# Start-up reordering: image loads and transposes ahead of weight preparation, threshold and filter work moved into the step before the first product, with PSUM banks reassigned

A Trainium2 kernel in raw Bass, reviewed for correctness before it was run.

## The reference

~~~python
import numpy as np
import jax
import jax.numpy as jnp
def _softmax(x, axis=-1):
    return jax.nn.softmax(x, axis=axis)
def _gelu(x):
    return jax.nn.gelu(x, approximate=True)
def _silu(x):
    return jax.nn.silu(x)
def _sigmoid(x):
    return jax.nn.sigmoid(x)
def _layernorm(x, axis=-1, eps=1e-5):
    m = jnp.mean(x, axis=axis, keepdims=True)
    v = jnp.var(x, axis=axis, keepdims=True)
    return (x - m) / jnp.sqrt(v + eps)
def _scatter_add(tgt, idx, src, axis=0):
    return tgt.at[idx].add(src)
def _segment_sum(src, seg, n):
    return jax.ops.segment_sum(src, seg, n)
kernel_name = 'mk_conv_preact_d1_conv_nhwc256_26b083'
def setup_inputs(seed: int = 0):
    np.random.seed(seed)
    _w = jnp.asarray
    def _rec_inputs():
        import jax
        import jax.numpy as jnp
        _gk = jax.random.key(seed)
        x = -0.0003957 + 1 * jax.random.normal(jax.random.fold_in(_gk, 1), (16, 56, 56, 256), jnp.float32)
        return x
    x = _rec_inputs()
    def _L0_conv_setup():
        import jax, jax.numpy as jnp
        import numpy as np
        def _threshold(w):
            return 0.7 * jnp.mean(jnp.abs(w))
        def _compute_alpha(w):
            t = _threshold(w)
            kept = jnp.where(w > t, w, 0.0) + jnp.where(w < -t, w, 0.0)
            kept_abs = jnp.abs(kept)
            n = jnp.sum((kept_abs > 0).astype(w.dtype))
            return jnp.sum(kept_abs) / n
        def _ternary(w):
            t = _threshold(w)
            return jnp.sign(jnp.sign(w + t) + jnp.sign(w - t))
        key = jax.random.key(seed)
        k1, k2 = jax.random.split(key)
        x = jax.random.normal(k1, (16, 56, 56, 256), dtype=jnp.float32)
        W = jax.random.normal(k2, (3, 3, 256, 256), dtype=jnp.float32) * 0.02
        b = jnp.zeros((256,), dtype=jnp.float32)
        return {'x': x, 'W': W, 'b': b}
    _L0_conv_all = _L0_conv_setup()
    _L0_conv_in = {k: v for k, v in _L0_conv_all.items() if k in ('W', 'b', )}
    del _L0_conv_all
    return {
        "x": x,
        "L0_conv_W": _L0_conv_in["W"],
        "L0_conv_b": _L0_conv_in["b"],
    }
def reference(x, L0_conv_W, L0_conv_b):
    import jax
    import jax.numpy as jnp
    def _L0_conv_ref(x, W, b):
        import jax, jax.numpy as jnp
        import numpy as np
        def _threshold(w):
            return 0.7 * jnp.mean(jnp.abs(w))
        def _compute_alpha(w):
            t = _threshold(w)
            kept = jnp.where(w > t, w, 0.0) + jnp.where(w < -t, w, 0.0)
            kept_abs = jnp.abs(kept)
            n = jnp.sum((kept_abs > 0).astype(w.dtype))
            return jnp.sum(kept_abs) / n
        def _ternary(w):
            t = _threshold(w)
            return jnp.sign(jnp.sign(w + t) + jnp.sign(w - t))
        alpha = _compute_alpha(W)
        w_q = alpha * _ternary(W)
        y = jax.lax.conv_general_dilated(x, w_q, window_strides=(1, 1), padding='SAME', dimension_numbers=('NHWC', 'HWIO', 'NHWC'))
        return jax.nn.relu(y + b)
    def _gn(v, G=32, eps=1e-5):
        B_, H_, W_, C_ = v.shape
        g = v.reshape(B_, H_, W_, G, C_ // G)
        m = jnp.mean(g, axis=(1, 2, 4), keepdims=True)
        s = jnp.var(g, axis=(1, 2, 4), keepdims=True)
        return ((g - m) / jnp.sqrt(s + eps)).reshape(v.shape)
    def _ln_c(v, eps=1e-6):
        m = jnp.mean(v, axis=-1, keepdims=True)
        s = jnp.var(v, axis=-1, keepdims=True)
        return (v - m) / jnp.sqrt(s + eps)
    def _ln_t(v, eps=1e-5):
        m = jnp.mean(v, axis=-1, keepdims=True)
        s = jnp.var(v, axis=-1, keepdims=True)
        return (v - m) / jnp.sqrt(s + eps)
    def _to_tokens(v):
        B_, H_, W_, C_ = v.shape
        return v.reshape(B_, H_ * W_, C_)
    def _from_tokens(t, like):
        return t.reshape(like.shape)
    x = x + _L0_conv_ref(_gn(x), L0_conv_W, L0_conv_b)
    return x
_drawn_inputs = setup_inputs
def setup_inputs(seed=0):
    import zlib
    import numpy as np
    out = dict(_drawn_inputs(seed))
    spreads = {'L0_conv_b': (0.0, 0.1)}
    factors = {}
    for name, (base, spread) in spreads.items():
        noise = np.random.default_rng([zlib.crc32(name.encode()), seed]).standard_normal(out[name].shape)
        drawn = base * np.exp(spread * noise) if base else spread * noise
        out[name] = jnp.asarray(drawn.astype(out[name].dtype))
    for name, factor in factors.items():
        out[name] = (out[name] * factor).astype(out[name].dtype)
    return out
~~~

## The kernel before

This version passed the check below.

~~~python
from contextlib import ExitStack
import concourse.bass as bass
from concourse import mybir
F32 = mybir.dt.float32
F16 = mybir.dt.float16
ALU = mybir.AluOpType
ACT = mybir.ActivationFunctionType
BATCH, ROWS, COLS, CH = 16, 56, 56, 256
KH, KW = 3, 3
P = 128
HALVES = CH // P
GROUP_CH = CH // 32
EPS = 1e-5
THRESHOLD = 0.7
SPLIT_SCALE = 128.0
QUARTERS = 4
UNITS = BATCH * QUARTERS
UROWS = ROWS // QUARTERS
PAIRS = UROWS // 2
NPOS = PAIRS * COLS
BLOCK = 2 * COLS
BLOCKS = UROWS // 2
BATCHES = ((0, 4), (4, 3))
PCOLS = COLS + 2
TROWS = 4 * PAIRS
BANK = 512
XSLOTS = 8
ZSLOTS = 4
LEAD = 5
FILTER = (1, 2, 0, 3)
FIRST_ROW = (0, 2 * PAIRS, 3 * PAIRS, 1)
ROW_STEP = (2, 1, 1, 2)
TIN_GAPS = (0, 1, 2, 3)
TOUT_GAPS = ((5, 7), (1, 3))
MEAN_GAP, VAR_GAP = 5, 7
CHAIN = 8
def build(nc, x, w, b, out):
    x_units = x.rearrange("n h w c -> (n h w) c").rearrange("(u t p) c -> u p t c", t=BLOCKS, p=BLOCK)
    out_units = out.rearrange("n h w c -> (n h w) c").rearrange("(u t p) c -> u p t c", t=BLOCKS, p=BLOCK)
    n_weights = KH * KW * CH * CH
    w_len = n_weights // P
    w_row = w_len // KH
    with ExitStack() as ctx:
        def sb(name, shape, dt=F32):
            return ctx.enter_context(nc.sbuf_tensor(name, shape, dt))
        def ps(name, shape):
            return ctx.enter_context(nc.psum_tensor(name, shape, F32))
        def sem(name):
            return ctx.enter_context(nc.semaphore(name))
        x_nat = sb("x_nat", [P, XSLOTS, BLOCKS, CH])
        xT = sb("xT", [P, 2, HALVES, ROWS + 2, COLS])
        U = sb("U", [P, HALVES, TROWS, COLS])
        Z = sb("Z", [P, ZSLOTS, 2, HALVES, TROWS, PCOLS], F16)
        results = sb("results", [P, 7 * NPOS])
        Y = results[:, 0:4 * NPOS].rearrange("p (c n) -> p c n", c=2)
        AB = results[:, 4 * NPOS:6 * NPOS].rearrange("p (j n) -> p j n", j=2)
        m1_sb = results[:, 6 * NPOS:7 * NPOS]
        filt = sb("filt", [P, 4, KW, HALVES, CH], F16)
        ident = sb("ident", [P, P])
        ones = sb("ones", [P, P])
        group_avg = sb("group_avg", [P, P])
        bias = sb("bias", [P, HALVES])
        part_sums = sb("part_sums", [P, HALVES, QUARTERS * 2, 6])
        ch_stats = sb("ch_stats", [P, HALVES, 2])
        mean = sb("mean", [P, HALVES])
        neg2mean = sb("neg2mean", [P, HALVES])
        dev = sb("dev", [P, HALVES])
        spread = sb("spread", [P, HALVES])
        var = sb("var", [P, HALVES])
        std = sb("std", [P, HALVES])
        inv0 = sb("inv0", [P, HALVES])
        corr = sb("corr", [P, HALVES])
        scale = sb("scale", [P, HALVES])
        w_ter = sb("w_ter", [P, KH, w_row], F16)
        w_sum = sb("w_sum", [P, KH])
        thr = sb("thr", [P, 1])
        neg_thr = sb("neg_thr", [P, 1])
        kept = sb("kept", [P, 2])
        kept_all = sb("kept_all", [P, 2])
        inv_n = sb("inv_n", [P, 1])
        alpha = sb("alpha", [P, 1])
        w_raw = x_nat[:, 5:8].rearrange("p s t c -> p (s t c)")[:, 0:w_len].rearrange("p (k n) -> p k n", k=KH)
        w_abs = Z[:, 2:4].rearrange("p s a h r c -> p (s a h r c)")[:, 0:2 * w_len].bitcast(F32).rearrange(
            "p (k n) -> p k n", k=KH)
        w_mark = results[:, 0:w_len // 2].bitcast(F16).rearrange("p (k n) -> p k n", k=KH)
        M1 = ps("M1", [P, BANK])
        M2 = ps("M2", [P, BANK])
        M03 = ps("M03", [P, 2, 2, BANK])
        tin = ps("tin", [P, BANK])
        tout = ps("tout", [P, BANK])
        w_loaded = [sem(f"w_loaded{k}") for k in range(KH)]
        b_loaded = sem("b_loaded")
        x_loaded = [sem(f"x_loaded{i}") for i in range(XSLOTS)]
        x_stored = sem("x_stored")
        consts_made = sem("consts_made")
        pads_made = sem("pads_made")
        w_abs_made = sem("w_abs_made")
        w_sums = sem("w_sums")
        thr_made = sem("thr_made")
        below_made = sem("below_made")
        ter_made = sem("ter_made")
        filt_step = sem("filt_step")
        kept_step = sem("kept_step")
        kept_summed = sem("kept_summed")
        alpha_step = sem("alpha_step")
        tin_done = sem("tin_done")
        xt_evac = sem("xt_evac")
        bn_done = sem("bn_done")
        ch_stats_ready = sem("ch_stats_ready")
        group_sums = sem("group_sums")
        spread_ready = sem("spread_ready")
        var_read = sem("var_read")
        std_made = sem("std_made")
        stat_step = sem("stat_step")
        u_made = sem("u_made")
        hi_made = sem("hi_made")
        lo_made = sem("lo_made")
        mm_done = sem("mm_done")
        m1_copied = sem("m1_copied")
        ab_made = sem("ab_made")
        y_made = sem("y_made")
        relu_made = sem("relu_made")
        tout_done = sem("tout_done")
        added = sem("added")
        def transposed(u, n):
            return tout if type(u) is int and u < QUARTERS and n % 2 else tin
        block = ctx.enter_context(nc.Block())
        def present(s, inside):
            if inside:
                return True, True, True, True
            return s + LEAD < UNITS, 0 <= s + 1 < UNITS, 0 <= s < UNITS, s >= 1
        @block.sync
        def _(sp):
            for k in range(KH):
                sp.dma_start(w_raw[:, k].rearrange("p (n c) -> p n c", c=CH),
                             w[k].rearrange("b (k p) c -> p (b k) c", p=P)).then_inc(w_loaded[k], 16)
            for u in range(XSLOTS):
                if u == 5:
                    sp.wait_ge(ter_made, KH)
                    sp.wait_ge(below_made, KH)
                    sp.wait_ge(w_abs_made, KH)
                sp.dma_start(x_nat[0:BLOCK, u], x_units[u]).then_inc(x_loaded[u], 16)
            def store(s, slot):
                sp.wait_ge(added, 4 * s + 4)
                sp.dma_start(out_units[s], x_nat[0:BLOCK, slot]).then_inc(x_stored, 16)
                sp.wait_ge(x_stored, 16 * s + 16)
            with sp.Fori(0, UNITS // XSLOTS - 1) as k:
                for slot in range(XSLOTS):
                    store(k * XSLOTS + slot, slot)
                    sp.dma_start(x_nat[0:BLOCK, slot], x_units[k * XSLOTS + (slot + XSLOTS)]
                                 ).then_inc(x_loaded[slot], 16)
            for s in range(UNITS - XSLOTS, UNITS):
                store(s, s % XSLOTS)
        @block.gpsimd
        def _(pool):
            pool.dma_start(bias[:, :], b.rearrange("(h p) -> p h", p=P),
                           allow_slow_non_contiguous=True).then_inc(b_loaded, 16)
            pool.memset(ones[:, :], 1.0).then_inc(consts_made, 1)
            pool.memset(ident[:, :], 0.0).then_inc(consts_made, 1)
            pool.memset(group_avg[:, :], 1.0 / GROUP_CH).then_inc(consts_made, 1)
            pool.memset(Z[:, 0:2, :, :, :, 0:PCOLS:PCOLS - 1].rearrange("p s a h r c -> p (s a h r) c"),
                        0.0).then_inc(pads_made, 1)
            pool.wait_ge(consts_made, 3)
            pool.affine_select(out=ident[:, :], in_=ident[:, :], compare_op=ALU.not_equal, fill=1.0, base=0,
                               pattern=[[-1, P]], channel_multiplier=1).then_inc(consts_made, 1)
            g_view = group_avg[:, :].rearrange("p (g e) -> p g e", e=GROUP_CH)
            pool.affine_select(out=g_view, in_=g_view, compare_op=ALU.is_ge, fill=0.0, base=0,
                               pattern=[[-GROUP_CH, P // GROUP_CH], [0, GROUP_CH]],
                               channel_multiplier=1).then_inc(consts_made, 1)
            pool.wait_ge(consts_made, 5)
            pool.affine_select(out=g_view, in_=g_view, compare_op=ALU.is_ge, fill=0.0, base=GROUP_CH - 1,
                               pattern=[[GROUP_CH, P // GROUP_CH], [0, GROUP_CH]],
                               channel_multiplier=-1).then_inc(consts_made, 1)
            pool.wait_ge(thr_made, 2)
            for k in range(KH):
                pool.tensor_scalar(w_mark[:, k], w_raw[:, k], neg_thr[:, :], None, ALU.is_le
                                   ).then_inc(below_made, 1)
            pool.wait_ge(ter_made, KH)
            pool.wait_ge(w_abs_made, KH)
            pool.tensor_scalar(w_mark, w_abs, thr[:, :], None, ALU.is_gt).then_inc(kept_step, 1)
            pool.wait_ge(kept_step, 1)
            pool.tensor_tensor(w_abs, w_abs, w_mark, ALU.mult).then_inc(kept_step, 1)
            pool.wait_ge(kept_summed, 2)
            pool.memset(Z[:, 2:4, :, :, :, 0:PCOLS:PCOLS - 1].rearrange("p s a h r c -> p (s a h r) c"),
                        0.0).then_inc(pads_made, 1)
        @block.scalar
        def _(act):
            for k in range(KH):
                act.wait_ge(w_loaded[k], 16)
                act.activation(w_abs[:, k], w_raw[:, k], ACT.Abs, accum_out=w_sum[:, k:k + 1]
                               ).then_inc(w_abs_made, 1)
            def evacuate(u, j, n):
                half, (first, count) = n // 2, BATCHES[n % 2]
                t, par = j % QUARTERS, j // QUARTERS % 2
                act.wait_ge(tin_done, 4 * u + n + 1)
                if t == 0 and n == 0 and not (type(u) is int and u < 2 * QUARTERS):
                    act.wait_ge(u_made, 2 * u - 2 * QUARTERS)
                row = 1 + UROWS * t + 2 * first
                act.activation(xT[:, par, half, row:row + 2 * count, :].rearrange("p r c -> p (r c)"),
                               transposed(u, n)[:, 0:count * BLOCK], ACT.Copy).then_inc(xt_evac, 1)
            def high(v, j, half):
                slot = j % ZSLOTS
                act.wait_ge(u_made, 2 * v + half + 1)
                if half == 0:
                    if type(v) is int and v < 2:
                        act.wait_ge(pads_made, 1)
                    else:
                        act.wait_ge(pads_made, 2)
                        act.wait_ge(mm_done, 8 * v - 15)
                act.activation(Z[:, slot, 0, half, :, 1:COLS + 1], U[:, half], ACT.Copy,
                               scale=scale[:, half:half + 1]).then_inc(hi_made, 1)
            def copy_m1(s, c):
                act.wait_ge(mm_done, 8 * s + 4 * c + 1)
                if not (type(s) is int and 2 * s + c < 1):
                    act.wait_ge(ab_made, 2 * s + c)
                act.activation(m1_sb[:, :], M1[:, 0:NPOS], ACT.Copy).then_inc(m1_copied, 1)
            def relu(s, c):
                act.wait_ge(y_made, 2 * s + c + 1)
                act.activation(Y[:, c], Y[:, c], ACT.Relu, bias=bias[:, c:c + 1],
                               scale=alpha[:, :]).then_inc(relu_made, 1)
            def step(s, j, inside=False):
                do_tin, do_tr, do_mm, do_end = present(s, inside)
                if do_end:
                    relu(s - 1, 1)
                if do_tr and (j + 1) % QUARTERS == 0:
                    m4 = s + 1
                    act.wait_ge(var_read, (j_image(m4) + 1) if type(s) is int else image_of(s, j + 1) + 1)
                    act.activation(std[:, :], var[:, :], ACT.Sqrt).then_inc(std_made, 1)
                if do_tin:
                    evacuate(s + LEAD, j + LEAD, 0)
                if do_mm:
                    copy_m1(s, 0)
                if do_tr:
                    high(s + 1, j + 1, 0)
                if do_tin:
                    for n in (1, 2, 3):
                        evacuate(s + LEAD, j + LEAD, n)
                if do_mm:
                    if type(s) is int and s == 0:
                        act.wait_ge(b_loaded, 16)
                        act.wait_ge(alpha_step, 3)
                    relu(s, 0)
                    copy_m1(s, 1)
                if do_tr:
                    high(s + 1, j + 1, 1)
                if type(s) is int and s == -1:
                    act.wait_ge(kept_step, 1)
                    act.wait_ge(filt_step, 5)
                    act.activation(w_ter[:, :], w_mark, ACT.Copy, accum_out=kept[:, 0:1]).then_inc(kept_summed, 1)
                    act.wait_ge(kept_step, 2)
                    act.activation(w_abs, w_abs, ACT.Copy, accum_out=kept[:, 1:2]).then_inc(kept_summed, 1)
            def j_image(n):
                return n // QUARTERS
            def image_of(s, j):
                return images[0] * 2 + j // QUARTERS
            images = [None]
            for s in range(-LEAD, 1):
                step(s, s)
            with act.Fori(0, (UNITS - 8) // 8) as k:
                images[0] = k
                for j in range(1, 9):
                    step(k * 8 + j, j, True)
            for s in range(UNITS - 7, UNITS + 1):
                step(s, s)
        @block.vector
        def _(dve):
            dve.wait_ge(w_sums, 1)
            dve.tensor_scalar(thr[:, :], tout[:, 0:1], 1.0 / n_weights, THRESHOLD, ALU.mult, ALU.mult
                              ).then_inc(thr_made, 1)
            dve.wait_ge(thr_made, 1)
            dve.tensor_scalar(neg_thr[:, :], thr[:, :], -1.0, None, ALU.mult).then_inc(thr_made, 1)
            for k in range(KH):
                dve.wait_ge(below_made, k + 1)
                dve.scalar_tensor_tensor(w_ter[:, k], w_raw[:, k], thr[:, :], w_mark[:, k],
                                         ALU.is_ge, ALU.subtract).then_inc(ter_made, 1)
            dve.wait_ge(ter_made, KH)
            flat = [filt[:, i].rearrange("p k h c -> p (k h c)") for i in range(4)]
            dve.tensor_tensor(flat[3], w_ter[:, 0], w_ter[:, 2], ALU.add).then_inc(filt_step, 1)
            dve.wait_ge(filt_step, 1)
            dve.tensor_tensor(flat[1], flat[3], w_ter[:, 1], ALU.add).then_inc(filt_step, 1)
            dve.tensor_tensor(flat[2], flat[3], w_ter[:, 1], ALU.subtract).then_inc(filt_step, 1)
            dve.tensor_scalar(flat[0], w_ter[:, 0], -2.0, None, ALU.mult).then_inc(filt_step, 1)
            dve.wait_ge(filt_step, 3)
            dve.tensor_scalar(flat[3], w_ter[:, 2], 2.0, None, ALU.mult).then_inc(filt_step, 1)
            def make_alpha():
                dve.wait_ge(w_sums, 2)
                dve.tensor_copy(kept_all[:, :], tout[:, 2:4]).then_inc(alpha_step, 1)
                dve.wait_ge(alpha_step, 1)
                dve.reciprocal(inv_n[:, :], kept_all[:, 0:1]).then_inc(alpha_step, 1)
                dve.wait_ge(alpha_step, 2)
                dve.scalar_tensor_tensor(alpha[:, :], kept_all[:, 1:2], 0.5 / SPLIT_SCALE, inv_n[:, :],
                                         ALU.mult, ALU.mult).then_inc(alpha_step, 1)
            def partial_stats(u, j, n):
                half, (first, count) = n // 2, BATCHES[n % 2]
                t, par = j % QUARTERS, j // QUARTERS % 2
                dve.wait_ge(xt_evac, 4 * u + n + 1)
                row = 1 + UROWS * t + 2 * first
                dve.bn_stats(part_sums[:, half, 2 * t + n % 2],
                             xT[:, par, half, row:row + 2 * count, :].rearrange("p r c -> p (r c)")
                             ).then_inc(bn_done, 1)
            def channel_stats():
                for half in range(HALVES):
                    ins = dve.bn_aggr(ch_stats[:, half], part_sums[:, half].rearrange("p n k -> p (n k)"))
                ins.then_inc(ch_stats_ready, 1)
            def group_mean(m):
                at = m * CHAIN
                dve.wait_ge(group_sums, 2 * m + 1)
                dve.tensor_copy(mean[:, :], tin[:, 0:HALVES]).then_inc(stat_step, 1)
                dve.wait_ge(stat_step, at + 1)
                dve.tensor_tensor(dev[:, :], ch_stats[:, :, 0], mean[:, :], ALU.subtract).then_inc(stat_step, 1)
                dve.wait_ge(stat_step, at + 2)
                dve.tensor_tensor(spread[:, :], dev[:, :], dev[:, :], ALU.mult).then_inc(stat_step, 1)
                dve.tensor_scalar(neg2mean[:, :], mean[:, :], -2.0, None, ALU.mult)
                dve.wait_ge(stat_step, at + 3)
                dve.tensor_tensor(spread[:, :], spread[:, :], ch_stats[:, :, 1], ALU.add).then_inc(spread_ready, 1)
            def group_var(m):
                dve.wait_ge(group_sums, 2 * m + 2)
                dve.tensor_scalar(var[:, :], tin[:, 8:8 + HALVES], EPS, None, ALU.add).then_inc(var_read, 1)
            def group_scale(m, par):
                at = m * CHAIN
                for half in range(HALVES):
                    dve.tensor_scalar(xT[:, par, half, 0:ROWS + 2:ROWS + 1, :],
                                      ones[:, 0:2 * COLS].rearrange("p (r c) -> p r c", r=2),
                                      mean[:, half:half + 1], None, ALU.mult)
                dve.wait_ge(std_made, m + 1)
                dve.reciprocal(inv0[:, :], std[:, :]).then_inc(stat_step, 1)
                dve.wait_ge(stat_step, at + 4)
                dve.tensor_tensor(corr[:, :], inv0[:, :], inv0[:, :], ALU.mult).then_inc(stat_step, 1)
                dve.wait_ge(stat_step, at + 5)
                dve.tensor_tensor(corr[:, :], corr[:, :], var[:, :], ALU.mult).then_inc(stat_step, 1)
                dve.wait_ge(stat_step, at + 6)
                dve.tensor_scalar(corr[:, :], corr[:, :], -0.5 * SPLIT_SCALE, 1.5 * SPLIT_SCALE,
                                  ALU.mult, ALU.add).then_inc(stat_step, 1)
                dve.wait_ge(stat_step, at + 7)
                dve.tensor_tensor(scale[:, :], corr[:, :], inv0[:, :], ALU.mult).then_inc(stat_step, 1)
                dve.wait_ge(stat_step, at + 8)
            def transform(j, half):
                t, par = j % QUARTERS, j // QUARTERS % 2
                row = UROWS * t
                src, dst = xT[:, par, half], U[:, half]
                dve.tensor_tensor(dst[:, 0:UROWS].rearrange("p r c -> p (r c)"),
                                  src[:, row + 2:row + 2 + UROWS].rearrange("p r c -> p (r c)"),
                                  src[:, row:row + UROWS].rearrange("p r c -> p (r c)"), ALU.subtract)
                even, odd = src[:, row + 1:row + 1 + UROWS:2], src[:, row + 2:row + 2 + UROWS:2]
                dve.scalar_tensor_tensor(dst[:, UROWS:UROWS + PAIRS], even, neg2mean[:, half:half + 1], odd,
                                         ALU.add, ALU.add)
                dve.tensor_tensor(dst[:, UROWS + PAIRS:TROWS], odd, even, ALU.subtract).then_inc(u_made, 1)
            def low(v, j, half):
                slot = j % ZSLOTS
                dve.wait_ge(hi_made, 2 * v + half + 1)
                dve.scalar_tensor_tensor(Z[:, slot, 1, half, :, 1:COLS + 1], U[:, half],
                                         scale[:, half:half + 1], Z[:, slot, 0, half, :, 1:COLS + 1],
                                         ALU.mult, ALU.subtract).then_inc(lo_made, 1)
            def sum_and_difference(s, c):
                dve.wait_ge(m1_copied, 2 * s + c + 1)
                dve.wait_ge(mm_done, 8 * s + 4 * c + 2)
                dve.tensor_tensor(AB[:, 0], m1_sb[:, :], M2[:, 0:NPOS], ALU.add)
                dve.tensor_tensor(AB[:, 1], m1_sb[:, :], M2[:, 0:NPOS], ALU.subtract).then_inc(ab_made, 1)
            def join(s, c, first=False):
                dve.wait_ge(mm_done, 8 * s + 4 * c + 4)
                dve.wait_ge(ab_made, 2 * s + c + 1)
                if c == 1:
                    dve.wait_ge(tout_done, 4 * s + 1)
                elif not first:
                    dve.wait_ge(tout_done, 4 * s - 2)
                dve.tensor_tensor(Y[:, c].rearrange("p (r j c) -> p j r c", j=2, c=COLS),
                                  AB[:, :].rearrange("p j (r c) -> p j r c", c=COLS),
                                  M03[:, c, :, 0:NPOS].rearrange("p j (r c) -> p j r c", c=COLS),
                                  ALU.add).then_inc(y_made, 1)
            def add_residual(s, j, c, n):
                first, count = BATCHES[n]
                dve.wait_ge(tout_done, 4 * s + 2 * c + n + 1)
                dst = x_nat[0:BLOCK, j % XSLOTS, first:first + count, c * P:(c + 1) * P]
                dve.tensor_tensor(dst, dst, tout[0:BLOCK, 0:count * P].rearrange("p (t c) -> p t c", c=P),
                                  ALU.add).then_inc(added, 1)
            def step(s, j, image, inside=False):
                do_tin, do_tr, do_mm, do_end = present(s, inside)
                u, v = s + LEAD, s + 1
                last_quarter = do_tin and (j + LEAD) % QUARTERS == QUARTERS - 1
                if do_end:
                    join(s - 1, 1)
                    add_residual(s - 1, j - 1, 0, 1)
                if do_tr and (j + 1) % QUARTERS == 0:
                    m = image(j + 1)
                    group_var(m)
                    group_scale(m, (j + 1) // QUARTERS % 2)
                if do_tr:
                    transform(j + 1, 0)
                if do_tin:
                    partial_stats(u, j + LEAD, 0)
                if do_mm:
                    sum_and_difference(s, 0)
                if do_end:
                    add_residual(s - 1, j - 1, 1, 0)
                if do_tin:
                    partial_stats(u, j + LEAD, 1)
                if do_tr:
                    low(v, j + 1, 0)
                if do_tin:
                    partial_stats(u, j + LEAD, 2)
                if type(s) is int and s == 0:
                    make_alpha()
                if do_mm:
                    join(s, 0, first=type(s) is int and s == 0)
                if do_end:
                    add_residual(s - 1, j - 1, 1, 1)
                if do_tin:
                    partial_stats(u, j + LEAD, 3)
                if last_quarter:
                    dve.wait_ge(bn_done, 4 * u + 4)
                if do_tr:
                    transform(j + 1, 1)
                if last_quarter:
                    channel_stats()
                if do_mm:
                    sum_and_difference(s, 1)
                if last_quarter:
                    group_mean(image(j + 2))
                if do_mm:
                    add_residual(s, j, 0, 0)
                if do_tr:
                    low(v, j + 1, 1)
            for s in range(-LEAD, 1):
                step(s, s, lambda n: n // QUARTERS)
            with dve.Fori(0, (UNITS - 8) // 8) as k:
                for j in range(1, 9):
                    step(k * 8 + j, j, lambda n: k * 2 + n // QUARTERS, True)
            for s in range(UNITS - 7, UNITS + 1):
                step(s, s, lambda n: n // QUARTERS)
        @block.tensor
        def _(pe):
            pe.wait_ge(consts_made, 1)
            for k in range(KH):
                pe.wait_ge(w_abs_made, k + 1)
                ins = pe.matmul(tout[:, 0:1], ones[:, :], w_sum[:, k:k + 1], start=k == 0, stop=k == KH - 1)
            ins.then_inc(w_sums, 1)
            pe.wait_ge(consts_made, 6)
            def transpose_x(u, j, n):
                half, (first, count) = n // 2, BATCHES[n % 2]
                if n == 0:
                    slot = j % XSLOTS
                    pe.wait_ge(x_loaded[slot], 16 * load_round[0] + 16)
                if type(u) is int and u < QUARTERS:
                    if 4 * u + n == 1:
                        pe.wait_ge(thr_made, 1)
                    if 4 * u + n > 1:
                        pe.wait_ge(xt_evac, 4 * u + n - 1)
                else:
                    pe.wait_ge(xt_evac, 4 * u + n)
                if j % QUARTERS == 0 and n == 0 and not (type(u) is int and u == 0):
                    pe.wait_ge(var_read, stats_read[0])
                for i in range(count):
                    ins = pe.transpose(transposed(u, n)[:, i * BLOCK:(i + 1) * BLOCK],
                                       x_nat[0:BLOCK, j % XSLOTS, first + i, half * P:(half + 1) * P],
                                       ident[0:BLOCK, 0:BLOCK])
                ins.then_inc(tin_done, 1)
            load_round = [0]
            stats_read = [0]
            def transpose_y(s, c, n):
                first, count = BATCHES[n]
                if n == 0:
                    pe.wait_ge(relu_made, 2 * s + c + 1)
                if not (type(s) is int and 4 * s + 2 * c + n == 0):
                    pe.wait_ge(added, 4 * s + 2 * c + n)
                for i in range(count):
                    ins = pe.transpose(tout[0:BLOCK, i * P:(i + 1) * P],
                                       Y[:, c, (first + i) * BLOCK:(first + i + 1) * BLOCK], ident[:, :])
                ins.then_inc(tout_done, 1)
            def product(s, j, c, i):
                past = 2 * s + c
                if i == 1:
                    target = M1[:, 0:NPOS]
                    free, count = m1_copied, past
                elif i == 2:
                    target = M2[:, 0:NPOS]
                    free, count = ab_made, past
                else:
                    target = M03[:, c, i // 3, 0:NPOS]
                    free, count = y_made, past - 1
                if i != 3 and not (type(count) is int and count < 1):
                    pe.wait_ge(free, count)
                n = 0
                for kw in range(KW):
                    for half in range(HALVES):
                        for part in range(2):
                            first, row_step = FIRST_ROW[i], ROW_STEP[i]
                            ins = pe.matmul(target, filt[:, i, kw, half, c * P:(c + 1) * P],
                                            Z[:, j % ZSLOTS, part, half,
                                              first:first + row_step * (PAIRS - 1) + 1:row_step, kw:kw + COLS],
                                            start=n == 0, stop=n == 2 * KW * HALVES - 1)
                            n += 1
                ins.then_inc(mm_done, 1)
            def step(s, j, image, inside=False):
                do_tin, do_tr, do_mm, do_end = present(s, inside)
                load_round[0] = image(j + LEAD, 2 * QUARTERS)
                stats_read[0] = image(j + LEAD, QUARTERS)
                last_quarter = do_tin and (j + LEAD) % QUARTERS == QUARTERS - 1
                if do_mm:
                    pe.wait_ge(hi_made, 2 * s + 2)
                    pe.wait_ge(lo_made, 2 * s + 2)
                if type(s) is int and s == 0:
                    pe.wait_ge(filt_step, 5)
                for g in range(8):
                    if do_mm:
                        product(s, j, g // 4, FILTER[g % 4])
                    if type(s) is int and s == 0 and g == 0:
                        pe.wait_ge(kept_summed, 2)
                        pe.matmul(tout[:, 2:4], ones[:, :], kept[:, :], start=True, stop=True).then_inc(w_sums, 1)
                    if do_tin and g in TIN_GAPS:
                        transpose_x(s + LEAD, j + LEAD, TIN_GAPS.index(g))
                    if do_end and g in TOUT_GAPS[1]:
                        transpose_y(s - 1, 1, TOUT_GAPS[1].index(g))
                    if do_mm and g in TOUT_GAPS[0]:
                        transpose_y(s, 0, TOUT_GAPS[0].index(g))
                    if last_quarter and g == MEAN_GAP:
                        m = image(j + 2, QUARTERS)
                        pe.wait_ge(ch_stats_ready, m + 1)
                        pe.wait_ge(xt_evac, 16 * m + 16)
                        pe.matmul(tin[:, 0:HALVES], group_avg[:, :], ch_stats[:, :, 0],
                                  start=True, stop=True).then_inc(group_sums, 1)
                    if last_quarter and g == VAR_GAP:
                        m = image(j + 2, QUARTERS)
                        pe.wait_ge(spread_ready, m + 1)
                        pe.matmul(tin[:, 8:8 + HALVES], group_avg[:, :], spread[:, :],
                                  start=True, stop=True).then_inc(group_sums, 1)
            for s in range(-LEAD, 1):
                step(s, s, lambda n, size: n // size)
            with pe.Fori(0, (UNITS - 8) // 8) as k:
                for j in range(1, 9):
                    step(k * 8 + j, j, lambda n, size: k * (8 // size) + n // size, True)
            for s in range(UNITS - 7, UNITS + 1):
                step(s, s, lambda n, size: n // size)
def kernel(x, L0_conv_W, L0_conv_b):
    import numpy as _np
    import concourse.bacc as _bacc
    from concourse.bass_utils import run_bass_kernel_spmd as _run
    nc = _bacc.Bacc("TRN2", target_bir_lowering=False, num_devices=1)
    arrays, args = {}, []
    for name, a in (("x", x), ("w", L0_conv_W), ("b", L0_conv_b)):
        a = _np.ascontiguousarray(a)
        arrays[name] = a
        args.append(nc.dram_tensor(name, a.shape, mybir.dt.from_np(a.dtype), kind="ExternalInput").ap())
    args.append(nc.dram_tensor("out", arrays["x"].shape, F32, kind="ExternalOutput").ap())
    build(nc, *args)
    return _run(nc, [arrays], core_ids=[0]).results[0]["out"]
~~~

## The change

The start-up of the kernel was serialised behind the weight load and the ternary threshold. The change loads the first four image units first and transposes them through four PSUM banks, borrowing M1 and M2, so normalisation statistics start at once. Weight sizes, threshold and filters are then prepared in the step before the first product, with the masks made on the Vector engine inside the filter buffer. The two weight totals move from `tout` to the still idle bank `M03[:, 1, 1]`.

~~~diff
--- before.py
+++ after.py
@@ -87,8 +87,9 @@
         M2 = ps("M2", [P, BANK])
         M03 = ps("M03", [P, 2, 2, BANK])
         tin = ps("tin", [P, BANK])
         tout = ps("tout", [P, BANK])
+        w_totals = M03[:, 1, 1]
         w_loaded = [sem(f"w_loaded{k}") for k in range(KH)]
         b_loaded = sem("b_loaded")
         x_loaded = [sem(f"x_loaded{i}") for i in range(XSLOTS)]
         x_stored = sem("x_stored")
@@ -122,23 +123,23 @@
         relu_made = sem("relu_made")
         tout_done = sem("tout_done")
         added = sem("added")
         def transposed(u, n):
-            return tout if type(u) is int and u < QUARTERS and n % 2 else tin
+            return (tin, tout, M1, M2)[n] if type(u) is int and u < QUARTERS else tin
         block = ctx.enter_context(nc.Block())
         def present(s, inside):
             if inside:
                 return True, True, True, True
             return s + LEAD < UNITS, 0 <= s + 1 < UNITS, 0 <= s < UNITS, s >= 1
         @block.sync
         def _(sp):
-            for k in range(KH):
-                sp.dma_start(w_raw[:, k].rearrange("p (n c) -> p n c", c=CH),
-                             w[k].rearrange("b (k p) c -> p (b k) c", p=P)).then_inc(w_loaded[k], 16)
             for u in range(XSLOTS):
+                if u == QUARTERS:
+                    for k in range(KH):
+                        sp.dma_start(w_raw[:, k].rearrange("p (n c) -> p n c", c=CH),
+                                     w[k].rearrange("b (k p) c -> p (b k) c", p=P)).then_inc(w_loaded[k], 16)
                 if u == 5:
                     sp.wait_ge(ter_made, KH)
-                    sp.wait_ge(below_made, KH)
                     sp.wait_ge(w_abs_made, KH)
                 sp.dma_start(x_nat[0:BLOCK, u], x_units[u]).then_inc(x_loaded[u], 16)
             def store(s, slot):
                 sp.wait_ge(added, 4 * s + 4)
@@ -170,26 +171,22 @@
             pool.wait_ge(consts_made, 5)
             pool.affine_select(out=g_view, in_=g_view, compare_op=ALU.is_ge, fill=0.0, base=GROUP_CH - 1,
                                pattern=[[GROUP_CH, P // GROUP_CH], [0, GROUP_CH]],
                                channel_multiplier=-1).then_inc(consts_made, 1)
-            pool.wait_ge(thr_made, 2)
-            for k in range(KH):
-                pool.tensor_scalar(w_mark[:, k], w_raw[:, k], neg_thr[:, :], None, ALU.is_le
-                                   ).then_inc(below_made, 1)
-            pool.wait_ge(ter_made, KH)
-            pool.wait_ge(w_abs_made, KH)
+            pool.wait_ge(thr_made, 1)
             pool.tensor_scalar(w_mark, w_abs, thr[:, :], None, ALU.is_gt).then_inc(kept_step, 1)
             pool.wait_ge(kept_step, 1)
             pool.tensor_tensor(w_abs, w_abs, w_mark, ALU.mult).then_inc(kept_step, 1)
             pool.wait_ge(kept_summed, 2)
             pool.memset(Z[:, 2:4, :, :, :, 0:PCOLS:PCOLS - 1].rearrange("p s a h r c -> p (s a h r) c"),
                         0.0).then_inc(pads_made, 1)
         @block.scalar
         def _(act):
-            for k in range(KH):
-                act.wait_ge(w_loaded[k], 16)
-                act.activation(w_abs[:, k], w_raw[:, k], ACT.Abs, accum_out=w_sum[:, k:k + 1]
-                               ).then_inc(w_abs_made, 1)
+            def weight_sizes():
+                for k in range(KH):
+                    act.wait_ge(w_loaded[k], 16)
+                    act.activation(w_abs[:, k], w_raw[:, k], ACT.Abs, accum_out=w_sum[:, k:k + 1]
+                                   ).then_inc(w_abs_made, 1)
             def evacuate(u, j, n):
                 half, (first, count) = n // 2, BATCHES[n % 2]
                 t, par = j % QUARTERS, j // QUARTERS % 2
                 act.wait_ge(tin_done, 4 * u + n + 1)
@@ -219,14 +216,20 @@
                 act.activation(Y[:, c], Y[:, c], ACT.Relu, bias=bias[:, c:c + 1],
                                scale=alpha[:, :]).then_inc(relu_made, 1)
             def step(s, j, inside=False):
                 do_tin, do_tr, do_mm, do_end = present(s, inside)
+                if type(s) is int and s == -1:
+                    weight_sizes()
                 if do_end:
                     relu(s - 1, 1)
                 if do_tr and (j + 1) % QUARTERS == 0:
                     m4 = s + 1
                     act.wait_ge(var_read, (j_image(m4) + 1) if type(s) is int else image_of(s, j + 1) + 1)
                     act.activation(std[:, :], var[:, :], ACT.Sqrt).then_inc(std_made, 1)
+                if type(s) is int and s == -1:
+                    high(0, 0, 0)
+                    high(0, 0, 1)
+                    do_tr = False
                 if do_tin:
                     evacuate(s + LEAD, j + LEAD, 0)
                 if do_mm:
                     copy_m1(s, 0)
@@ -263,29 +266,34 @@
             for s in range(UNITS - 7, UNITS + 1):
                 step(s, s)
         @block.vector
         def _(dve):
-            dve.wait_ge(w_sums, 1)
-            dve.tensor_scalar(thr[:, :], tout[:, 0:1], 1.0 / n_weights, THRESHOLD, ALU.mult, ALU.mult
-                              ).then_inc(thr_made, 1)
-            dve.wait_ge(thr_made, 1)
-            dve.tensor_scalar(neg_thr[:, :], thr[:, :], -1.0, None, ALU.mult).then_inc(thr_made, 1)
-            for k in range(KH):
-                dve.wait_ge(below_made, k + 1)
-                dve.scalar_tensor_tensor(w_ter[:, k], w_raw[:, k], thr[:, :], w_mark[:, k],
-                                         ALU.is_ge, ALU.subtract).then_inc(ter_made, 1)
-            dve.wait_ge(ter_made, KH)
-            flat = [filt[:, i].rearrange("p k h c -> p (k h c)") for i in range(4)]
-            dve.tensor_tensor(flat[3], w_ter[:, 0], w_ter[:, 2], ALU.add).then_inc(filt_step, 1)
-            dve.wait_ge(filt_step, 1)
-            dve.tensor_tensor(flat[1], flat[3], w_ter[:, 1], ALU.add).then_inc(filt_step, 1)
-            dve.tensor_tensor(flat[2], flat[3], w_ter[:, 1], ALU.subtract).then_inc(filt_step, 1)
-            dve.tensor_scalar(flat[0], w_ter[:, 0], -2.0, None, ALU.mult).then_inc(filt_step, 1)
-            dve.wait_ge(filt_step, 3)
-            dve.tensor_scalar(flat[3], w_ter[:, 2], 2.0, None, ALU.mult).then_inc(filt_step, 1)
+            def make_threshold():
+                dve.wait_ge(w_sums, 1)
+                dve.tensor_scalar(thr[:, :], w_totals[:, 0:1], 1.0 / n_weights, THRESHOLD, ALU.mult, ALU.mult
+                                  ).then_inc(thr_made, 1)
+                dve.wait_ge(thr_made, 1)
+                dve.tensor_scalar(neg_thr[:, :], thr[:, :], -1.0, None, ALU.mult).then_inc(thr_made, 1)
+            def make_filters():
+                dve.wait_ge(thr_made, 2)
+                flat = [filt[:, i].rearrange("p k h c -> p (k h c)") for i in range(4)]
+                for k in range(KH):
+                    dve.tensor_scalar(flat[k], w_raw[:, k], neg_thr[:, :], None, ALU.is_le).then_inc(below_made, 1)
+                for k in range(KH):
+                    dve.wait_ge(below_made, k + 1)
+                    dve.scalar_tensor_tensor(w_ter[:, k], w_raw[:, k], thr[:, :], flat[k],
+                                             ALU.is_ge, ALU.subtract).then_inc(ter_made, 1)
+                dve.wait_ge(ter_made, KH)
+                dve.tensor_tensor(flat[3], w_ter[:, 0], w_ter[:, 2], ALU.add).then_inc(filt_step, 1)
+                dve.wait_ge(filt_step, 1)
+                dve.tensor_tensor(flat[1], flat[3], w_ter[:, 1], ALU.add).then_inc(filt_step, 1)
+                dve.tensor_tensor(flat[2], flat[3], w_ter[:, 1], ALU.subtract).then_inc(filt_step, 1)
+                dve.tensor_scalar(flat[0], w_ter[:, 0], -2.0, None, ALU.mult).then_inc(filt_step, 1)
+                dve.wait_ge(filt_step, 3)
+                dve.tensor_scalar(flat[3], w_ter[:, 2], 2.0, None, ALU.mult).then_inc(filt_step, 1)
             def make_alpha():
                 dve.wait_ge(w_sums, 2)
-                dve.tensor_copy(kept_all[:, :], tout[:, 2:4]).then_inc(alpha_step, 1)
+                dve.tensor_copy(kept_all[:, :], w_totals[:, 2:4]).then_inc(alpha_step, 1)
                 dve.wait_ge(alpha_step, 1)
                 dve.reciprocal(inv_n[:, :], kept_all[:, 0:1]).then_inc(alpha_step, 1)
                 dve.wait_ge(alpha_step, 2)
                 dve.scalar_tensor_tensor(alpha[:, :], kept_all[:, 1:2], 0.5 / SPLIT_SCALE, inv_n[:, :],
@@ -383,8 +391,16 @@
                 if do_tr and (j + 1) % QUARTERS == 0:
                     m = image(j + 1)
                     group_var(m)
                     group_scale(m, (j + 1) // QUARTERS % 2)
+                if type(s) is int and s == -1:
+                    transform(0, 0)
+                    transform(0, 1)
+                    make_threshold()
+                    low(0, 0, 0)
+                    low(0, 0, 1)
+                    make_filters()
+                    do_tr = False
                 if do_tr:
                     transform(j + 1, 0)
                 if do_tin:
                     partial_stats(u, j + LEAD, 0)
@@ -428,24 +444,23 @@
             for s in range(UNITS - 7, UNITS + 1):
                 step(s, s, lambda n: n // QUARTERS)
         @block.tensor
         def _(pe):
-            pe.wait_ge(consts_made, 1)
-            for k in range(KH):
-                pe.wait_ge(w_abs_made, k + 1)
-                ins = pe.matmul(tout[:, 0:1], ones[:, :], w_sum[:, k:k + 1], start=k == 0, stop=k == KH - 1)
-            ins.then_inc(w_sums, 1)
             pe.wait_ge(consts_made, 6)
+            def sum_sizes():
+                for k in range(KH):
+                    pe.wait_ge(w_abs_made, k + 1)
+                    ins = pe.matmul(w_totals[:, 0:1], ones[:, :], w_sum[:, k:k + 1],
+                                    start=k == 0, stop=k == KH - 1)
+                ins.then_inc(w_sums, 1)
             def transpose_x(u, j, n):
                 half, (first, count) = n // 2, BATCHES[n % 2]
                 if n == 0:
                     slot = j % XSLOTS
                     pe.wait_ge(x_loaded[slot], 16 * load_round[0] + 16)
                 if type(u) is int and u < QUARTERS:
-                    if 4 * u + n == 1:
-                        pe.wait_ge(thr_made, 1)
-                    if 4 * u + n > 1:
-                        pe.wait_ge(xt_evac, 4 * u + n - 1)
+                    if 4 * u + n > 3:
+                        pe.wait_ge(xt_evac, 4 * u + n - 3)
                 else:
                     pe.wait_ge(xt_evac, 4 * u + n)
                 if j % QUARTERS == 0 and n == 0 and not (type(u) is int and u == 0):
                     pe.wait_ge(var_read, stats_read[0])
@@ -494,8 +509,10 @@
                 do_tin, do_tr, do_mm, do_end = present(s, inside)
                 load_round[0] = image(j + LEAD, 2 * QUARTERS)
                 stats_read[0] = image(j + LEAD, QUARTERS)
                 last_quarter = do_tin and (j + LEAD) % QUARTERS == QUARTERS - 1
+                if type(s) is int and s == -1:
+                    sum_sizes()
                 if do_mm:
                     pe.wait_ge(hi_made, 2 * s + 2)
                     pe.wait_ge(lo_made, 2 * s + 2)
                 if type(s) is int and s == 0:
@@ -504,9 +521,9 @@
                     if do_mm:
                         product(s, j, g // 4, FILTER[g % 4])
                     if type(s) is int and s == 0 and g == 0:
                         pe.wait_ge(kept_summed, 2)
-                        pe.matmul(tout[:, 2:4], ones[:, :], kept[:, :], start=True, stop=True).then_inc(w_sums, 1)
+                        pe.matmul(w_totals[:, 2:4], ones[:, :], kept[:, :], start=True, stop=True).then_inc(w_sums, 1)
                     if do_tin and g in TIN_GAPS:
                         transpose_x(s + LEAD, j + LEAD, TIN_GAPS.index(g))
                     if do_end and g in TOUT_GAPS[1]:
                         transpose_y(s - 1, 1, TOUT_GAPS[1].index(g))
~~~

## The check

The check is the build for the chip, then a run in the instruction-level simulator with its race detector on. The run must end, and the outputs must be finite and agree with the reference within bounds. The ways it can end:

A. it passes
B. a data race: two accesses to the same memory (SBUF, PSUM or DRAM) that nothing orders, a PSUM bank conflict among them
C. a semaphore race: a wait that different increments can meet, or an increment or clear that is not ordered with a wait and can change what the wait sees
D. deadlock or hang: instructions wait on each other for ever, whether the build finds the cycle, the simulator stops, or the run times out
E. NaN or inf turns up in an output or on the way
F. wrong values: finite, but they differ from the reference by more than the check allows
G. a read of memory that was never written or still holds another tile's data, or an access out of bounds
H. the build refuses the kernel: no space, an operand or instruction that the hardware rules do not allow, or a check of the builder such as low-precision accumulation
I. the chip stops the program with an error

## The review, before the run

**The new home of the weight totals (most doubtful).** `w_totals = M03[:, 1, 1]` is also the target of `product(0, 0, 1, 3)`, at g=7 of step 0. That product has no wait of its own, because `i != 3` excludes it. The i=0 product before it has count `past - 1 = 0`, so it does not wait either.

The Vector engine reads `w_totals[:, 2:4]` in `make_alpha` during the same step. The order comes from elsewhere: at g=5 the PE runs `transpose_y(0, 0, 0)`, which waits `relu_made >= 1`. The Scalar engine's `relu(0, 0)` waits `alpha_step` 3, which follows the `tensor_copy` of the totals. So g=6 and g=7 come after the read.

The earlier read of column 0 must precede the `kept` matmul into the same bank. That matmul waits `kept_summed` 2, which needs `kept_step`, which needs `thr_made` 1, raised by that read. Safe.

**Four-bank transposes.** For u<4, gap n uses bank n of `(tin, tout, M1, M2)`. Bank n was last filled by (u-1, n), whose evacuation makes `xt_evac` equal 4u+n-3. The wait is exactly that, and the first four need none.

At u=3 the PE waits `xt_evac` 16 before the mean matmul into `tin`. This also frees `tout`, M1 and M2 for step 0, so the unguarded first products into M1 and M2 are ordered. From u=4 everything returns to `tin` with `xt_evac >= 4u+n`.

**Raw weights under x slots 5 to 7.** The readers are the Scalar Abs (`w_abs_made` 3, waited by SP), the Vector `is_le` and the Vector `is_ge`. The `below_made` wait was dropped from SP. However, the Vector engine waits `below_made` k+1 before each `ter_made` increment, so `ter_made` 3 covers both. Pool no longer reads `w_raw`.

**Pool's mask over w_abs.** The explicit `w_abs_made` wait is gone. `thr_made` 1 follows `w_sums` 1, which follows the PE's wait on `w_abs_made` 3, so the order is transitive. `w_abs` lies in Z slots 2 and 3. The early `high(0, ...)` uses slot 0. Slot 2 is first used at v=2, behind `pads_made` 2.

**Mask in filt.** `flat[0..2]` hold masks until `ter_made` 3 is waited. Then `flat[3]`, `flat[1]`, `flat[2]` and `flat[0]` are written. The last overwrite of `flat[3]` waits `filt_step` 3, after both its readers. The shapes agree at 1536 columns and the dtype is fp16 as before. `w_ter` is reused as a dump only after `filt_step` 5.

**w_mark against Y and AB.** It covers floats 0 to 2303 of `results`. The first AB write waits `m1_copied` 1, which the Scalar engine raises after both `kept` activations and after `kept_step` 2. Unchanged and safe.

**Deadlock, step -1.**
- SP issues x0–x3, the three weight loads and x4 without waiting.
- Scalar: Abs three times (`w_loaded`), Sqrt (`var_read` 1), two `high` (`u_made` 1 and 2), evacuations of u=4, then the kept sums.
- PE: `sum_sizes` (`w_abs_made` 3), then transposes of u=4 (`xt_evac` 16, `var_read` 1).
- Vector: variance (`group_sums` 2 from step -2), scale (`std_made` 1), two transforms, threshold (`w_sums` 1), two `low` (`hi_made` 1 and 2), filters, statistics of u=4.

Every wait looks back to something already issued. x5 waits for `ter_made`, which does not depend on x5.

Step 0: the `kept` matmul needs the Scalar tail of step -1, which needs `filt_step` 5 and Pool; both are available. `make_alpha` precedes `join(0, 0)` and needs from the Scalar engine only work that comes before the Scalar wait on `alpha_step`.

**Counts.** `u_made`, `hi_made` and `lo_made` still reach 2 in step -1. `do_tr = False` suppresses the ordinary calls on both engines, and comes after the Sqrt and `group_scale` blocks. The loop bodies are untouched, since the new branches test `type(s) is int`.

**Constants.** The Vector engine reads `ones` with no direct wait, but `xt_evac` follows the PE's `consts_made` 6.

**Numerics and build.** The ternary formula, alpha and accumulation are the same. PSUM remains eight banks. `M03[:, 1, 1]` is sliced like the other access patterns.

Least trust: the w_totals bank, held only through `relu_made`.

Chances: A 90%, B 4%, C 1%, D 2%, E 0.5%, F 1%, G 0.5%, H 1%, I 0%.

Forecast: A.

## The result

The version passed the check.

## Which parts matter

Each of these was run through the same check:

- the change without its part at lines 134 to 179 (from `for k in range(KH):`) of the kernel before: failed with a semaphore race ("SemaphoreRace: DVE (I-1051) waits for semaphore $118 below_made >= 1, which can be met by Pool (I-304) (incremented it to 1) and also by DVE (I-1047) (incremented it to 4), DVE (I-1048) (incremented it to 5), DVE (I-1049) (incremented it to 6): on hardware the wait may pass after either.")

## Why

The version passes because each moved or merged access is ordered by a semaphore wait, direct or chained, and each semaphore count still has one meaning.

**One engine behind `below_made`.** This is the place a run decides. The `is_le` masks moved from Pool to the Vector engine:

`dve.tensor_scalar(flat[k], w_raw[:, k], neg_thr[:, :], None, ALU.is_le).then_inc(below_made, 1)`

The Pool loop that raised the same semaphore is deleted, so only the Vector engine takes it to 3.

With lines 134 to 179 left as before, Pool raises it three times and the Vector engine three more. The tool then reports that `below_made >= 1` "can be met by Pool (I-304) (incremented it to 1) and also by DVE (I-1047) (incremented it to 4)". Deleting the Pool loop therefore belongs with the move. That run reports only this fault, so it says nothing about the order of the loads, which sits in the same part.

**Raw weights under x slots 5 to 7.** SP drops its `below_made` wait and keeps `ter_made` 3 and `w_abs_made` 3. Each `ter_made` increment follows `dve.wait_ge(below_made, k + 1)`, so `ter_made` 3 implies that all `is_le` reads of `w_raw` are done. Dropping `ter_made` as well would let the load of x5 overwrite weights still being read (not run).

**The bank of the totals.** `w_totals = M03[:, 1, 1]` is written by PE and read by the Vector engine.
- Column 0 is read before `thr_made` 1. Pool waits for that before raising `kept_step`. The Scalar engine then raises `kept_summed` to 2, and PE waits for 2 before the `kept` matmul.
- Columns 2:4 are read in `make_alpha`. The next writer of the bank is `product(0, 0, 1, 3)` at g=7, which has no wait of its own. At g=5, `transpose_y` waits for `relu_made` 1, and `relu(0, 0)` follows `alpha_step` 3.

Placing the totals in `M03[:, 0, 0]` would lose this cover. `product(0, 0, 0, 0)` writes that bank at g=2, ahead of g=5, with no wait against the Vector read (not run).

**Four borrowed banks.** For u<4, gap n always uses the same bank. `pe.wait_ge(xt_evac, 4 * u + n - 3)` names the evacuation of unit u-1, same n: for u=1, n=0 it asks for 1. At step -2 the mean matmul waits for `xt_evac` 16, which frees `tout`, M1 and M2 before step 0. The first products into M1 and M2 need an earlier wait of this kind, since their counts are 0 and they skip their own; the u=4 transposes wait for `xt_evac` 16 as well. Waiting for 4u+n-4 would allow a bank to be written while its evacuation still runs (not run).

**Masks inside `filt`.** `flat[0]` to `flat[2]` hold masks only until `dve.wait_ge(ter_made, KH)`. The filter values are written after that. A row of masks and a row of filters both have 1536 fp16 columns.

**Step -1 cannot close a cycle.** The Scalar engine runs `weight_sizes`, the Sqrt, two `high`, the evacuations of u=4, then the `kept` sums. The Vector engine runs `transform` twice, `make_threshold`, `low` twice, then `make_filters`. If the `kept` sums came before `high`, the Scalar engine would wait for `filt_step` 5 while the Vector engine, at `low`, waited for `hi_made` 1 ahead of `make_filters`: a deadlock (not run). `do_tr = False` keeps `u_made`, `hi_made` and `lo_made` at 2 in this step.

**What is not settled.** No run leaves out the bank choice, the four-bank transposes or the step -1 order alone. Those rest on reading the code plus the one clean pass. Whether the start becomes shorter is not shown.

## On a chip

The Trainium skill's PSUM page says that two engines on one bank and quadrant at the same time raise an error, and that no arbitration hides it; the borrowed banks rely on the semaphore waits in the code and on each engine's own order. The pass supports those chains, but no chip run is shown, and nothing shown says whether the new start-up order saves time.

## The review in hindsight

The forecast was right. Its deciding step was to treat `w_totals` as the most doubtful place and find the cover in another instruction: "at g=5 the PE runs `transpose_y(0, 0, 0)`, which waits `relu_made >= 1`". The four-bank count, "makes `xt_evac` equal 4u+n-3. The wait is exactly that", closed the second risk with a number.

There is one real gap. The review used `below_made` to justify dropping SP's wait and noted "Pool no longer reads `w_raw`". It never said that the Vector engine is now the only engine that raises `below_made`. That is the property the left-out run shows to matter: with Pool's loop kept, the same waits become a semaphore race. The deleted Pool lines in the diff show it, and counting three increments from one engine would have closed letter C for this semaphore.

## What to carry to other kernels

When work moves from one engine to another and keeps its semaphore, check that the old engine's increments are gone; the left-out run shows that increments from both engines let one wait be met by either, which is reported as a semaphore race. When a PSUM bank gets a second, early use, find the next instruction on another engine that reads or writes it and follow the waits back to the last access before it, since the Trainium skill's PSUM page says that the hardware does not arbitrate such accesses.
